# Rotary cross-attention, product-key expert lookup, ReLU attention and mixture of experts

A Trainium2 kernel in raw Bass, and a series of changes to it. Each change is traced through the code, then its result is given.

The first stage runs over eight batches, each with 64 units of eight head pairs by eight key tiles. PE makes scores, DVE clips them, ACT exponentiates them, and Pool and DVE share the denominator sums. The smaller products (transposed inputs, keys, queries, values, denominators, outputs) pass through two `ps_m` banks, counted by `misc_ready` and `misc_evicted`. Rotated keys go from `kraw` through `krope` on Pool and DVE to a high and low split in `ksplit`, where SP copies stack the halves. A later stage picks product-key experts on DVE with a counted chain of steps, then runs ReLU attention and the gated expert blocks; semaphores order all of it across engines.

## The inputs

The reference program's inputs, by name, type and shape:

~~~text
x: float32 [8, 512, 256]
ctx_1024: float32 [8, 1024, 256]
mask_1xSxS2_ff0: float32 [1, 512, 1024]
g_xattn: float32 [2]
g_ffn: float32 [2]
L0_xattn_cos: float32 [1024, 32]
L0_xattn_sin: float32 [1024, 32]
L0_xattn_ln_lat_g: float32 [256]
L0_xattn_ln_lat_b: float32 [256]
L0_xattn_ln_ctx_g: float32 [256]
L0_xattn_ln_ctx_b: float32 [256]
L0_xattn_Wq: float32 [256, 1024]
L0_xattn_Wkv: float32 [256, 2048]
L0_xattn_Wo: float32 [1024, 256]
L0_xattn_bo: float32 [256]
L0_ffn_Wq: float32 [4, 64, 256]
L0_ffn_bq: float32 [4, 64]
L0_ffn_gamma: float32 [4, 64]
L0_ffn_beta: float32 [4, 64]
L0_ffn_sk1: float32 [128, 32]
L0_ffn_sk2: float32 [128, 32]
L0_ffn_latents: float32 [4096, 64]
L0_ffn_W1: float32 [64, 128]
L0_ffn_W2: float32 [128, 512]
L1_xattn_kernel_q: float32 [1, 1, 256, 256]
L1_xattn_kernel_k: float32 [1, 1, 256, 256]
L1_xattn_kernel_v: float32 [1, 1, 256, 256]
L1_xattn_bias_q: float32 [256]
L1_xattn_bias_k: float32 [256]
L1_xattn_bias_v: float32 [256]
L1_ffn_router_DE: float32 [256, 8]
L1_ffn_w_in_shared_FD: float32 [512, 256]
L1_ffn_w_out_shared_DF: float32 [256, 512]
L1_ffn_w_swiglu_FD: float32 [512, 256]
L1_ffn_w_in_eDF: float32 [8, 256, 512]
L1_ffn_w_swiglu_eDF: float32 [8, 256, 512]
L1_ffn_w_out_eFD: float32 [8, 512, 256]
~~~

## The kernel

This version passes the check below. Parts that the changes do not touch are left out, as marked.

~~~python
from contextlib import ExitStack
import numpy as np
import concourse.bass as bass
import concourse.mybir as mybir
from concourse.alu_op_type import AluOpType as ALU
F32 = mybir.dt.float32
U32 = mybir.dt.uint32
F32R = mybir.dt.float32r
ACT = mybir.ActivationFunctionType
AX = mybir.AxisListType
P = 128
BATCH, SEQ, DIM, CTX = 8, 512, 256, 1024
HEADS, DHEAD = 16, 64
INNER = HEADS * DHEAD
DC = DIM // P
XT = SEQ // P
KT = CTX // P
PAIRS = HEADS // 2
HALF = 512
EPS = 1e-5
CLIP, SCALE = 11.0, DHEAD ** -0.5
class Shared:
    def __init__(self, nc, ctx):
        self.gate = ctx.enter_context(nc.sbuf_tensor("gate", [P, 4], F32))
        self.ident = ctx.enter_context(nc.sbuf_tensor("ident", [P, P], F32))
        self.eps = ctx.enter_context(nc.sbuf_tensor("epsilon", [P, 16], F32))
        self.mhalf = ctx.enter_context(nc.sbuf_tensor("minus_half", [P, 16], F32))
    def hold_residual(self, nc, ctx):
        self.x = ctx.enter_context(nc.sbuf_tensor("x_res", [P, BATCH, XT, DIM], F32))
UNITS = PAIRS * KT
SCORE_SLOTS, PROB_SLOTS = 2, 4
ADD_LAG = 2
POOL_TILES = KT // 2
DEN_AT, V_AT = 2, (4, 7)
RECIP_AT, RECIP_CUTS = (3, 4, 5), (0, 192, 352, SEQ)
ROPE_AT = 1
K_AT = 6
AV_LAG = 2
def attention_extras(i):
    t, kt = divmod(i, KT)
    out = []
    if t + 2 < PAIRS and kt == K_AT:
        out += [("k", t + 2, h) for h in range(2)]
    if t + 1 < PAIRS and kt == 2:
        out.append(("q", t + 1))
    if kt == DEN_AT and t >= 1:
        out.append(("den", t - 1))
    if t < 4 and kt in V_AT:
        out.append(("v", 2 * t + V_AT.index(kt), 1))
    return out
def attention_lead(i):
    return {UNITS - 4: [("ctxT", 0, 0)], UNITS - 3: [("ctxT", 1, 0), ("ctxT", 0, 1)],
            UNITS - 2: [("ctxT", 1, 1), ("latT", 0), ("latT", 1)],
            UNITS - 1: [("k", 0, 0), ("k", 0, 1), ("q", 0)]}.get(i, [])
LEAD_V = [("v", kt, 0) for kt in range(KT)]
BOUNDARY = LEAD_V[:3] + [("den", PAIRS - 1)] + LEAD_V[3:] + [("o", m) for m in range(XT // 2)]
BOUNDARY += [("k", 1, h) for h in range(2)]
BATCH_TAIL = [("den", PAIRS - 1)] + [("o", m) for m in range(XT // 2)]
def attention_misc():
    order = [name for i in range(UNITS) for name in attention_lead(i)] + BOUNDARY
# ... lines 61 to 63 left out
def rope_attention(nc, sh, d):
    MISC = attention_misc()
    NM = len(MISC)
    with ExitStack() as ctx:
        def sb(name, shape, dtype=F32):
            return ctx.enter_context(nc.sbuf_tensor("s1_" + name, shape, dtype))
        def sem(name):
            return ctx.enter_context(nc.semaphore(name))
# ... lines 72 to 96 left out
        ps_s = [ctx.enter_context(nc.psum_tensor(f"ps_scores{i}", [P, 2 * SEQ], F32)) for i in range(SCORE_SLOTS)]
        ps_av = [ctx.enter_context(nc.psum_tensor(f"ps_av{i}", [P, SEQ], F32)) for i in range(2)]
        ps_m = [ctx.enter_context(nc.psum_tensor(f"ps_misc{i}", [P, HALF], F32)) for i in range(2)]
# ... lines 100 to 133 left out
        N_LOADS = 10
        MB = NM // 2
# ... lines 136 to 149 left out
        def _(sp):
            sp.dma_start(wkv[:], d["wkv"].rearrange("(c p) n -> p c n", p=P)).then_inc(loaded, 16)
            for n, name in enumerate(("lat_g", "lat_b", "ctx_g", "ctx_b")):
                sp.dma_start(affine[:, n, :], d[name]).then_inc(loaded, 16)
            sp.dma_start(wq[:], d["wq"].rearrange("(c p) n -> p c n", p=P)).then_inc(loaded, 16)
            sp.dma_start(cosT[:], d["cosT"]).then_inc(loaded, 16)
            sp.dma_start(sinT[:], d["sinT"]).then_inc(loaded, 16)
            sp.dma_start(wo[:], d["wo"].rearrange("(t p) n -> p t n", p=P)).then_inc(loaded, 16)
            sp.dma_start(bo[:], d["bo"].to_broadcast([P, DIM])).then_inc(loaded, 16)
            def pair(b, t):
                g = b * PAIRS + t
# ... lines 161 to 168 left out
                slot = qsplit[:, t % 2].bitcast(F32)
                for half in range(2):
                    sp.dma_start(slot[DHEAD * half:DHEAD * (half + 1), 1], slot[DHEAD:P, 0]).then_inc(q_second, 16)
                sp.wait_ge(k_lo_ready, g + 1)
                sp.sem_inc(passed, 1)
                kslot, lo = ksplit[:, t % 2].bitcast(F32), klo[:].bitcast(F32)
                sp.dma_start(kslot[DHEAD:P, 0], lo[0:DHEAD]).then_inc(k_stacked, 16)
                sp.dma_start(kslot[0:DHEAD, 1], lo[DHEAD:P]).then_inc(k_stacked, 16)
                sp.wait_ge(q_second, 32 * (g + 1))
                sp.sem_inc(passed, 1)
                sp.dma_start(slot[DHEAD:P, 0], slot[0:DHEAD, 0]).then_inc(q_first, 16)
            def store(b):
                for m in range(XT // 2):
                    wait_evicted(sp, b, ("o", m))
                    sp.sem_inc(passed, 1)
# ... lines 184 to 195 left out
        def _(pool):
            pool.sem_inc(x_stored, 16)
            nc.gpsimd.dma_start(context[:], d["ctx"][0]).then_inc(ctx_loaded, 16)
            nc.gpsimd.dma_start(x_in[:], d["x"][0]).then_inc(x_loaded, 16)
            nc.gpsimd.memset(ident[:], 0.0).then_inc(zeroed, 1)
            nc.gpsimd.memset(eps[:], EPS).then_inc(zeroed, 1)
            nc.gpsimd.memset(mhalf[:], -0.5).then_inc(zeroed, 1)
            pool.wait_ge(zeroed, 3)
            nc.gpsimd.affine_select(out=ident[:], in_=ident[:], compare_op=ALU.not_equal, fill=1.0, base=0,
                                    pattern=[[-1, P]], channel_multiplier=1).then_inc(ident_ready, 1)
            def ctx_power(b):
                pool.wait_ge(ctx_stats, b + 1)
                nc.gpsimd.tensor_tensor(crs[:], cmv[:, :, 1], eps[:, 0:KT], ALU.add).then_inc(ctx_eps, 1)
                pool.wait_ge(ctx_eps, b + 1)
                nc.gpsimd.tensor_tensor(crs[:], crs[:], mhalf[:, 0:KT], ALU.pow).then_inc(ctx_rstd, 1)
            def x_power(b, n):
                pool.wait_ge(x_sums, 2 * b + n + 1)
                nc.gpsimd.tensor_tensor(xrs[:], xmv[:, :, 1], eps[:, 0:XT], ALU.add).then_inc(x_eps, 1)
                pool.wait_ge(x_eps, 2 * b + n + 1)
                nc.gpsimd.tensor_tensor(xrs[:], xrs[:], mhalf[:, 0:XT], ALU.pow).then_inc(x_rstd, 1)
            def rope_cos(b, t):
                for h in range(2):
                    wait_evicted(pool, b, ("k", t, h))
                nc.gpsimd.tensor_tensor(krope[:], kraw[:], cosT[:], ALU.mult).then_inc(rope_parts, 1)
            def rope_sin(b, t):
                pool.wait_ge(kswap_ready, 64 * (b * PAIRS + t + 1))
                nc.gpsimd.tensor_tensor(kswap[:], kswap[:], sinT[:], ALU.mult).then_inc(rope_parts, 1)
            def add(b, t, kt):
                count = (b * PAIRS + t) * POOL_TILES
                p = probs[:, (t * KT + kt) % PROB_SLOTS, :]
                pool.wait_ge(exp_done, b * UNITS + t * KT + kt + 1)
                if kt == 1:
                    if t >= 1:
                        pool.wait_ge(added, (b * PAIRS + t - 1) * (KT - POOL_TILES) + 1)
                    nc.gpsimd.tensor_tensor(pool_sum[:], probs[:, t * KT % PROB_SLOTS, :], p, ALU.add)\
                        .then_inc(pool_added, 2)
                else:
                    pool.wait_ge(pool_added, count + kt)
                    nc.gpsimd.tensor_tensor(pool_sum[:], pool_sum[:], p, ALU.add).then_inc(pool_added, 1)
            def batch(b, last):
                pool.wait_ge(x_stored, 16 * b + 16)
                pool.wait_ge(x_normed, 2 * b + 1)
                for j in range(XT):
                    ins = nc.gpsimd.tensor_tensor(x_acc[:, j, :], x_in[:, j, :], bo[:], ALU.add)
                ins.then_inc(x_biased, 1)
                if not last:
                    stop_until(pool, misc_ready, made(b, ("ctxT", 1, 1)))
                    stop_until(pool, x_biased, b + 1)
                    nc.gpsimd.dma_start(context[:], d["ctx"][b + 1]).then_inc(ctx_loaded, 16)
                    nc.gpsimd.dma_start(x_in[:], d["x"][b + 1]).then_inc(x_loaded, 16)
                for t in range(PAIRS):
                    for kt in range(1, POOL_TILES):
                        add(b, t, kt)
                    if t + 2 < PAIRS:
                        rope_cos(b, t + 2)
                        rope_sin(b, t + 2)
                    if not last:
                        if t == 1:
                            ctx_power(b + 1)
                        elif t == 3:
                            x_power(b + 1, 0)
                        elif t == 4:
                            x_power(b + 1, 1)
                if not last:
                    for t in range(2):
                        rope_cos(b + 1, t)
                        rope_sin(b + 1, t)
            ctx_power(0)
            x_power(0, 0)
            x_power(0, 1)
            pool.wait_ge(tables_ready, 1)
            for t in range(2):
                rope_cos(0, t)
                rope_sin(0, t)
            with pool.Fori(0, BATCH - 1) as b:
                batch(b, False)
            batch(BATCH - 1, True)
        @block.scalar
        def _(act):
            nc.scalar.dma_start(gate[:], d["gates"].to_broadcast([P, 4])).then_inc(gates_in, 16)
            act.wait_ge(gates_in, 16)
            nc.scalar.activation(gate[:], gate[:], ACT.Tanh).then_inc(gates_ready, 1)
            act.wait_ge(loaded, 16 * N_LOADS)
            def evict(b, name):
                n = MISC[name]
                act.wait_ge(misc_ready, made(b, name))
                src, kind = ps_m[n % 2], name[0]
                if kind == "ctxT":
                    _, c, h = name
                    ins = nc.scalar.activation(ctxT[:, c, h * HALF:(h + 1) * HALF], src[:], ACT.Identity,
                                               scale=affine[:, 2, c:c + 1], bias=affine[:, 3, c:c + 1])
                elif kind == "latT":
                    c = name[1]
                    ins = nc.scalar.activation(latT[:, c, :], src[:], ACT.Identity,
                                               scale=affine[:, 0, c:c + 1], bias=affine[:, 1, c:c + 1])
                elif kind == "v":
                    _, kt, h = name
                    ins = nc.scalar.copy(v[:, kt, h * HALF:(h + 1) * HALF], src[:])
                elif kind == "k":
                    ins = nc.scalar.copy(kraw[:, name[2] * HALF:(name[2] + 1) * HALF], src[:])
                else:
                    nc.scalar.copy(qsplit[:, name[1] % 2, 0, 0, :], src[:]).then_inc(q_hi_ready, 1)
                    return
                ins.then_inc(misc_evicted[n % 2], 1)
            def k_hi(b, t):
                act.wait_ge(krope_ready, b * PAIRS + t + 1)
                nc.scalar.copy(ksplit[:, t % 2, 0, :], krope[:]).then_inc(k_hi_ready, 1)
                nc.scalar.copy(ksplit[DHEAD:P, t % 2, 1, :], krope[DHEAD:P, :]).then_inc(k_second_ready, 1)
            def boundary(b):
                for name in BOUNDARY:
                    if name == ("k", 1, 0):
                        act.wait_ge(k_lo_ready, b * PAIRS + 1)
                    if name not in BATCH_TAIL:
                        evict(b, name)
                    if name == LEAD_V[-1]:
                        k_hi(b, 0)
            def batch(b, last):
                for i in range(UNITS):
                    t, kt = divmod(i, KT)
                    act.wait_ge(clipped, b * UNITS + i + 1)
                    p = probs[:, i % PROB_SLOTS, :]
                    nc.scalar.activation(p, p, ACT.Exp, scale=SCALE).then_inc(exp_done, 1)
                    for name in attention_extras(i):
                        if name[0] == "k":
                            act.wait_ge(k_lo_ready, b * PAIRS + t + 2)
                        if name[0] != "den":
                            evict(b, name)
                    if t + 1 < PAIRS and kt == ROPE_AT:
                        k_hi(b, t + 1)
                    if not last:
                        for name in attention_lead(i):
                            if name[0] == "k":
                                act.wait_ge(k_lo_ready, (b + 1) * PAIRS)
                            evict(b + 1, name)
                if not last:
                    boundary(b + 1)
# ... lines 332 to 339 left out
        def _(dve):
# ... lines 341 to 343 left out
            def ctx_tile_stats(b, kt):
                if kt == 0:
                    dve.wait_ge(ctx_loaded, 16 * b + 16)
                nc.vector.bn_stats(cst[:, kt, :], context[:, kt, :]).then_inc(prep_seq, 1)
                if kt == KT - 1:
# ... lines 349 to 359 left out
            def x_stats(b, n):
                if n == 0:
                    dve.wait_ge(x_loaded, 16 * b + 16)
                for j in range(XT):
                    src = lat[:, j, :] if n else x_in[:, j, :]
                    nc.vector.bn_stats(xst[:, j, :], src).then_inc(prep_seq, 1)
                stop_until(dve, prep_seq, b * PREP + KT + (n + 1) * XT)
                for j in range(XT):
                    ins = nc.vector.bn_aggr(xmv[:, j, :], xst[:, j, :])
                ins.then_inc(x_sums, 1)
            def x_norm(b, n):
                dve.wait_ge(x_rstd, 2 * b + n + 1)
                for j in range(XT):
                    src = lat[:, j, :] if n else x_in[:, j, :]
                    ins = nc.vector.tensor_scalar(lat[:, j, :], src, xmv[:, j, 0:1], xrs[:, j:j + 1],
                                                  ALU.subtract, ALU.mult)
                ins.then_inc(x_normed, 1)
            PREP = KT + 2 * XT
            def prepare_slot(b, i):
# ... lines 379 to 382 left out
                    ctx_tile_norm(b, kt)
                elif (t, kt) == (3, 0):
                    x_stats(b, 0)
                elif (t, kt) == (4, 2):
                    x_norm(b, 0)
                elif (t, kt) == (4, 6):
                    dve.wait_ge(x_normed, 2 * b + 1)
                    x_stats(b, 1)
                elif (t, kt) == (5, 7):
                    x_norm(b, 1)
            def q_lo(b, t):
                n = MISC[("q", t)]
                dve.wait_ge(q_hi_ready, b * PAIRS + t + 1)
                slot = qsplit[:, t % 2, 0]
                nc.vector.tensor_tensor(slot[:, 1, :], ps_m[n % 2][:], slot[:, 0, :],
                                        ALU.subtract).then_inc(misc_evicted[n % 2], 1)
            def rope_sum(b, t):
                dve.wait_ge(rope_parts, 2 * (b * PAIRS + t + 1))
                nc.vector.tensor_tensor(krope[:], krope[:], kswap[:], ALU.add).then_inc(krope_ready, 1)
            def k_lo(b, t):
                dve.wait_ge(k_hi_ready, b * PAIRS + t + 1)
                nc.vector.tensor_tensor(klo[:], krope[:], ksplit[:, t % 2, 0, :], ALU.subtract).then_inc(k_lo_ready, 1)
            def add(b, i):
                t, kt = divmod(i, KT)
                if kt < POOL_TILES:
                    return
                first = kt == POOL_TILES
                dve.wait_ge(exp_done, b * UNITS + i + 1)
                dve.wait_ge(*added_count(b, i - 1))
                nc.vector.tensor_tensor(psum[:], pool_sum[:] if first else psum[:],
                                        probs[:, i % PROB_SLOTS, :], ALU.add).then_inc(added, 1)
            def reciprocals(b, t, part):
                n = MISC[("den", t)]
                c = slice(RECIP_CUTS[part], RECIP_CUTS[part + 1])
                if part == 0:
                    dve.wait_ge(misc_ready, made(b, ("den", t)))
                ins = nc.vector.reciprocal(recip[:, c], ps_m[n % 2][:, c])
                if part == len(RECIP_AT) - 1:
                    ins.then_inc(misc_evicted[n % 2], 1)
            def normalise(b, t):
                wait_evicted(dve, b, ("den", t))
                dve.wait_ge(probs_used, b * UNITS + (t + 1) * KT)
                nc.vector.tensor_tensor(oT[:, t, :], ps_av[t % 2][:], recip[:], ALU.mult).then_inc(recip_ready, 1)
            def batch(b, last):
                for i in range(UNITS + ADD_LAG):
                    t, kt = divmod(i, KT)
                    if i < UNITS:
                        dve.wait_ge(scores_ready, b * UNITS + i + 1)
                        if i >= PROB_SLOTS:
                            dve.wait_ge(probs_used, b * UNITS + i - PROB_SLOTS + 1)
                            dve.wait_ge(*added_count(b, i - PROB_SLOTS))
                        nc.vector.tensor_scalar(probs[:, i % PROB_SLOTS, :], ps_s[i % SCORE_SLOTS][:],
                                                CLIP / SCALE, -CLIP / SCALE, ALU.min, ALU.max).then_inc(clipped, 1)
                    if i >= ADD_LAG:
                        add(b, i - ADD_LAG)
                    if i < UNITS and t + 1 < PAIRS:
                        if kt == 3:
                            q_lo(b, t + 1)
                        if kt == ROPE_AT:
                            rope_sum(b, t + 1)
                    if i < UNITS and t >= 1:
                        if kt == 6:
                            normalise(b, t - 1)
                        if kt in RECIP_AT:
                            reciprocals(b, t - 1, RECIP_AT.index(kt))
                    if i < UNITS and t + 1 < PAIRS and kt == ROPE_AT + 1:
                        k_lo(b, t + 1)
                    if i < UNITS and not last:
                        prepare_slot(b + 1, i)
                if not last:
                    q_lo(b + 1, 0)
                for part in range(len(RECIP_AT)):
                    reciprocals(b, PAIRS - 1, part)
                normalise(b, PAIRS - 1)
                if not last:
                    rope_sum(b + 1, 0)
                    k_lo(b + 1, 0)
                dve.wait_ge(x_biased, b + 1)
                for m in range(XT // 2):
                    n = MISC[("o", m)]
                    dve.wait_ge(misc_ready, made(b, ("o", m)))
                    x = x_acc[:, 2 * m:2 * m + 2, :].rearrange("p j n -> p (j n)")
                    nc.vector.scalar_tensor_tensor(x, ps_m[n % 2][:], gate[:, 0:1], x, ALU.mult,
                                                   ALU.add).then_inc(misc_evicted[n % 2], 1)
            for kt in range(KT):
                ctx_tile_stats(0, kt)
# ... lines 469 to 474 left out
            x_norm(0, 1)
            dve.wait_ge(loaded, 16 * N_LOADS)
            for q in (0, 2):
                nc.vector.tensor_scalar(sinT[32 * q:32 * q + 32, :], sinT[32 * q:32 * q + 32, :], -1.0, None,
                                        ALU.mult)
            dve.wait_ge(gates_ready, 1)
            nc.vector.tensor_scalar(bo[:], bo[:], gate[:, 0:1], None, ALU.mult).then_inc(tables_ready, 1)
            q_lo(0, 0)
            rope_sum(0, 0)
# ... lines 484 to 577 left out
            def batch(b, last):
                for i in range(UNITS + AV_LAG):
                    if i < UNITS:
                        scores(b, i)
                        for name in attention_extras(i):
                            extra(b, name)
                        for name in attention_lead(i):
                            if last:
                                skip(b + 1, name)
                            else:
                                extra(b + 1, name)
                    if i >= AV_LAG:
                        values(b, i - AV_LAG)
                for name in BOUNDARY:
                    if name in BATCH_TAIL:
                        extra(b, name)
                    elif not last:
                        extra(b + 1, name)
                    else:
                        skip(b + 1, name)
# ... lines 598 to 609 left out
class RowNorm:
    def __init__(self, nc, ctx, sh, name, sem):
        def sb(part, shape):
            return ctx.enter_context(nc.sbuf_tensor(f"{name}_{part}", shape, F32))
# ... lines 614 to 642 left out
KEY_HEADS, D_QUERY, SUBKEYS, D_LATENT, D_HIDDEN = 4, 64, 128, 64, 128
EXPERTS = 4096
TOP = 8
PICKS = KEY_HEADS * TOP
QC = KEY_HEADS * D_QUERY // P
ET = EXPERTS // P
class KeyState:
    def __init__(self, nc, ctx):
        self.scale = ctx.enter_context(nc.sbuf_tensor("keys_scale", [P, QC], F32))
        self.shift = ctx.enter_context(nc.sbuf_tensor("keys_shift", [P, QC], F32))
def key_queries(nc, sh, ks, d, sem):
    with ExitStack() as ctx:
        def sb(name, shape):
            return ctx.enter_context(nc.sbuf_tensor("s2_" + name, shape, F32))
# ... lines 657 to 666 left out
        ps_t = [ctx.enter_context(nc.psum_tensor(f"s2_ps_t{c}", [P, HALF], F32)) for c in range(DC)]
        ps_q = [ctx.enter_context(nc.psum_tensor(f"s2_ps_q{c}", [P, HALF], F32)) for c in range(QC)]
        ps_x = ctx.enter_context(nc.psum_tensor("s2_ps_x", [P, XT, D_HIDDEN], F32))
        ps_h = [ctx.enter_context(nc.psum_tensor(f"s2_ps_h{c}", [P, 4, D_HIDDEN], F32)) for c in range(2)]
# ... lines 671 to 680 left out
        N_LOADS = 5
# ... lines 682 to 804 left out
LISTS = 2 * KEY_HEADS
GROUPS = XT * KEY_HEADS
HALVES = 2 * XT
HP = PICKS // 2
MOE, FF = 8, 512
FT = FF // P
BLOCKS = (MOE + 1) * FT
LOGIT_SLOTS = 4
FIRST_HALF = 3
# ... lines 814 to 819 left out
GATES_AT = 2
TAIL = 4
# ... lines 822 to 850 left out
def keys_and_layer1(nc, sh, ks, d, sem):
    with ExitStack() as ctx:
        def sb(name, shape, dt=F32):
            return ctx.enter_context(nc.sbuf_tensor("s3_" + name, shape, dt))
# ... lines 855 to 892 left out
        ps_m = [ctx.enter_context(nc.psum_tensor(f"s3_ps_m{c}", [P, HALF], F32)) for c in range(2)]
        ps_o = ctx.enter_context(nc.psum_tensor("s3_ps_o", [P, XT, DIM], F32))
        ps_a = [ctx.enter_context(nc.psum_tensor(f"s3_ps_a{c}", [P, HALF], F32)) for c in range(2)]
        ps_b = [ctx.enter_context(nc.psum_tensor(f"s3_ps_b{c}", [P, HALF], F32)) for c in range(2)]
# ... lines 897 to 920 left out
        N_LOADS, N_KEY_LOADS = 11, 5
        FIRST, LOOP, LAST = orders()
# ... lines 923 to 959 left out
            def batch(b, o, first):
                if o is LOOP:
                    stop_until(sp, used, HALVES * (b + 1))
                    sp.dma_start(qn[:], d["q_dram"][b + 1]).then_inc(q_loaded, 16)
                    sp.dma_start(proj[:], d["proj_dram"][b + 1]).then_inc(q_loaded, 16)
                for e in range(2):
                    expert_weights(b, e, first)
                if not first:
                    stop_until(sp, moe_out, b)
                    sp.dma_start(d["out"][b - 1], x_res[:, b - 1]).then_inc(stored, 16)
                if o is LOOP:
                    stop_until(sp, misc_made, o.made(b, ("v", KT // 2 - 1)))
                    sp.dma_start(ctxT[:], d["ctxT"][b + 1]).then_inc(ctx_loaded, 16)
                wait_out(sp, o, b, ("gatesT",))
                sp.sem_inc(passed, 1)
                sp.dma_start(d["gates_dram"], gatesT[:]).then_inc(gates_stored, 16)
                stop_until(sp, gates_stored, 16 * (b + 1))
                for e in range(MOE):
                    if e >= 2:
                        stop_until(sp, xg_ready, MOE * b + e - 1)
                    sp.dma_start(gates_all[:, e % 2, :],
                                 d["gates_dram"][e:e + 1, :].to_broadcast([P, SEQ])).then_inc(gates_in[e % 2], 16)
                    if e >= 2:
                        expert_weights(b, e, False)
# ... lines 984 to 1053 left out
            def batch(b, o):
                keys = o is LOOP
                if keys:
                    queries(b + 1)
                for name in o.names[:o.no[("q", DC - 1)] + 1 + (2 * QC if keys else 0)]:
                    if name[0] != "v":
                        take(o, b, name, b + 1)
                    if name == ("q", DC - 1):
                        for n in range(KT // 2):
                            wait_out(act, o, b, ("v", n))
                            v = vp[:, 2 * n:2 * n + 2, :].rearrange("p t n -> p (t n)")
                            nc.scalar.activation(v, v, ACT.Relu).then_inc(relued, 1)
                act.wait_ge(av_ready, KT * (b + 1))
                nc.scalar.activation(attn, ps_o[:].rearrange("p j n -> p (j n)"), ACT.Relu).then_inc(attn_out, 1)
                if keys:
                    for m in range(DC):
                        for h in range(2):
                            take(o, b, ("k", m, h))
                    exponentials(b + 1)
                for c in range(DC):
                    take(o, b, ("xT", 1, c))
                wait_out(act, o, b, ("router",))
                nc.scalar.activation(sig[:], rs[:], ACT.Sigmoid).then_inc(sig_ready, 1)
                for n in range(BLOCKS + TAIL):
                    if n == GATES_AT:
                        take(o, b, ("gatesT",))
                    if n < BLOCKS:
                        act.wait_ge(a_ready, b * BLOCKS + n + 1)
                        if n >= 2:
                            act.wait_ge(h_ready, b * BLOCKS + n - 1)
                        nc.scalar.activation(act_in[:, n % 2, :], ps_a[n % 2][:], ACT.Silu).then_inc(a_out, 1)
                    if keys and (half := half_step(n)) and half[1] == 1:
                        gelu(b + 1, half[0])
                    if keys and (j := tile_at(n, 1)) is not None:
                        take(o, b, ("accT", j))
# ... lines 1089 to 1109 left out
        def _(dve):
# ... lines 1111 to 1113 left out
            CHOICE_STEPS, ROUTE_STEPS = 11, 4
# ... lines 1115 to 1125 left out
            def choose(kb, piece, tile=None):
# ... lines 1127 to 1130 left out
                place = pick[:, 0:2 * n_g * TOP, :]
                def step(n, ins):
                    ins.then_inc(steps, 1)
                    stop_until(dve, steps, choices(kb, tile) * CHOICE_STEPS + n)
# ... lines 1135 to 1148 left out
                                            ALU.subtract).then_inc(diffs, 1)
                    step(3, ins)
                elif piece == 3:
                    nc.vector.tensor_scalar(digit[:, gs, 0, :], top_at[:, gs], 3, None, ALU.logical_shift_right)
                    step(4, nc.vector.tensor_scalar(digit[:, gs, 1, :], top_at[:, gs], 7, None, ALU.bitwise_and))
                    flat = digit[:, gs].rearrange("p g s k -> p (g s k)")
                    step(5, nc.vector.tensor_tensor(place, flat.unsqueeze(2).to_broadcast([P, 2 * n_g * TOP, TOP]),
                                                    digits[:].unsqueeze(1).to_broadcast([P, 2 * n_g * TOP, TOP]),
                                                    ALU.is_equal))
                elif piece == 4:
                    place4 = place.rearrange("p (l k) a -> p l k a", k=TOP)
                    at = best_at[:, js].rearrange("p j l a -> p (j l) a").unsqueeze(2)\
                        .to_broadcast([P, 2 * n_g, TOP, TOP])
                    step(6, nc.vector.tensor_tensor(place4, place4, at, ALU.mult))
                elif piece == 5:
                    step(7, nc.vector.tensor_reduce(part[:, gs].rearrange("p g s k -> p (g s k)"), place, AX.X, ALU.add))
                elif piece == 6:
                    step(8, nc.vector.scalar_tensor_tensor(expert[:, gs], part[:, gs, 0, :], float(SUBKEYS),
                                                           part[:, gs, 1, :], ALU.mult, ALU.add))
                    nc.vector.tensor_scalar(expert_at[:, picks], expert[:, gs].rearrange("p g k -> p (g k)"),
                                            float(EXPERTS - 1), None, ALU.min).then_inc(experts, 1)
                else:
                    dve.wait_ge(exps, choices(kb, tile) + 1)
                    step(9, nc.vector.tensor_reduce(prob_sum[:, gs], prob[:, gs], AX.X, ALU.add))
                    step(10, nc.vector.reciprocal(prob_sum[:, gs], prob_sum[:, gs]))
                    step(11, nc.vector.tensor_tensor(
                        prob[:, gs], prob[:, gs], prob_sum[:, gs].unsqueeze(2).to_broadcast([P, n_g, TOP]), ALU.mult))
            def combine(kb, u, quarter):
                n, done = u % 2, (HALVES * kb + u) * 3
                r = rows[:, n]
                if quarter == 0:
                    dve.wait_ge(gathered[n], 16 * HP * (HALVES // 2 * kb + u // 2 + 1))
                    nc.vector.tensor_tensor(prod[:].rearrange("p (k f) -> p k f", f=D_HIDDEN), r,
                                            proj[:, u // 2, :].unsqueeze(1).to_broadcast([P, HP, D_HIDDEN]),
                                            ALU.mult).then_inc(weighed, 1)
                elif quarter == 1:
                    dve.wait_ge(weighed, done + 1)
                    nc.vector.tensor_reduce(dots[:, n, :], prod[:].rearrange("p (k f) -> p k f", f=D_HIDDEN), AX.X,
                                            ALU.add).then_inc(dotted, 1)
                elif quarter == 2:
                    dve.wait_ge(gelued, HALVES * kb + u + 1)
                    w = prob[:].rearrange("p g k -> p (g k)")[:, u * HP:(u + 1) * HP]
                    nc.vector.tensor_tensor(dots[:, n, :], acts[:, n, :], w, ALU.mult).then_inc(weighed, 1)
                    dve.wait_ge(weighed, done + 2)
                    nc.vector.tensor_tensor(r, r, dots[:, n, :].unsqueeze(2).to_broadcast([P, HP, D_HIDDEN]),
                                            ALU.mult).then_inc(weighed, 1)
                else:
                    dve.wait_ge(weighed, done + 3)
                    nc.vector.tensor_reduce(acc[:, u % 4, :], r.rearrange("p k f -> p f k"), AX.X,
                                            ALU.add).then_inc(used, 1)
            def add_keys(o, b, kb, j):
                name = ("keys", j)
                wait_made(dve, o, b, name)
# ... lines 1202 to 1204 left out
            def route(o, b):
                def step(n, ins):
                    ins.then_inc(route_steps, 1)
                    stop_until(dve, route_steps, b * ROUTE_STEPS + n)
# ... lines 1209 to 1225 left out
                dve.wait_ge(sig_ready, b + 1)
                nc.vector.tensor_tensor(gates[:], gates[:], sig[:], ALU.mult).then_inc(gates_ready, 1)
            def gated(b, e):
                dve.wait_ge(gates_in[e % 2], 16 * (MOE // 2 * b + e // 2 + 1))
                nc.vector.tensor_tensor(xg[:, e % 2], xT[:], gates_all[:, e % 2, :].unsqueeze(1)
                                        .to_broadcast([P, DC, SEQ]), ALU.mult).then_inc(xg_ready, 1)
            def add_v_bias(o, b, n):
                name = ("v", n)
                wait_made(dve, o, b, name)
                nc.vector.tensor_tensor(vp[:, 2 * n:2 * n + 2, :].rearrange("p t n -> p (t n)"),
                                        ps_m[o.bank(name)][:], bv[:].rearrange("p t n -> p (t n)"),
                                        ALU.add).then_inc(misc_out[o.bank(name)], 1)
            def batch(b, o, before, b_before):
                keys = o is LOOP
                stop_until(dve, misc_out[before.bank(("keys", XT - 1))], before.out(b_before, ("keys", XT - 1)))
                norm.statistics(dve, 2 * b, b)
                if isinstance(b, int) and b == 0:
                    dve.wait_ge(loaded, 16 * N_LOADS)
                for n in range(2):
                    add_v_bias(o, b, n)
                norm.apply(dve, 2 * b, b)
# ... lines 1247 to 1251 left out
                for kt in range(KT):
# ... lines 1253 to 1255 left out
                    nc.vector.scalar_tensor_tensor(logits[:, kt % LOGIT_SLOTS, :], ps_a[kt % 2][:], 0.0,
                                                   maskT[:, kt, :], ALU.max, ALU.add).then_inc(s_out, 1)
                    if keys and kt < 2:
                        lists(o, b, b + 1, 2 + kt)
# ... lines 1260 to 1262 left out
                x = x_res[:, b].rearrange("p j n -> p (j n)")
                nc.vector.scalar_tensor_tensor(x, attn, gate[:, 1:2], x, ALU.mult, ALU.add).then_inc(x_done, 1)
                stop_until(dve, x_done, b + 1)
                norm.statistics(dve, 2 * b + 1, b)
# ... lines 1267 to 1272 left out
                for n in range(BLOCKS + TAIL):
                    if n < BLOCKS:
# ... lines 1275 to 1280 left out
                        nc.vector.tensor_tensor(hid[:, n % 2, :], act_in[:, n % 2, :], ps_b[n % 2][:],
                                                ALU.mult).then_inc(h_ready, 1)
                    elif n == BLOCKS:
                        dve.wait_ge(h_used, (b + 1) * BLOCKS)
                        nc.vector.scalar_tensor_tensor(x, ps_o[:].rearrange("p j n -> p (j n)"), gate[:, 3:4], x,
                                                       ALU.mult, ALU.add).then_inc(moe_out, 1)
                    if keys and (half := half_step(n)):
                        combine(b + 1, *half)
                    if keys and (j := tile_at(n, 2)) is not None:
                        add_keys(o, b, b + 1, j)
            for j in range(XT):
                lists(FIRST, 0, 0, j)
                for piece in range(8):
                    choose(0, piece, j)
            for u in range(HALVES):
                for quarter in range(4):
                    combine(0, u, quarter)
                if u % 2:
# ... lines 1299 to 1302 left out
            batch(BATCH - 1, LAST, LOOP, BATCH - 2)
        @block.tensor
        def _(pe):
            def make(o, b, name, kb=None):
                kind, k = name[0], o.bank(name)
                pe.wait_ge(misc_out[k], o.free(b, name))
                out = ps_m[k]
                if kind == "s":
                    _, j, c = name
                    if (j, c) == (0, 0):
                        pe.wait_ge(qn_ready, QC * (kb + 1))
                    ins = nc.tensor.matmul(out[:], qn[:, c, j * P:(j + 1) * P], subkeys[:], start=True, stop=True)
                elif kind == "accT":
                    j = name[1]
                    pe.wait_ge(used, HALVES * kb + 2 * j + 2)
                    for h in range(2):
                        ins = nc.tensor.matmul(out[:, 0:P], acc[:, (2 * j + h) % 4, :], ident[:], start=h == 0,
# ... lines 1320 to 1379 left out
            def batch(b, o):
                keys = o is LOOP
                for name in o.names[:o.no[("q", DC - 1)] + 1 + (2 * QC if keys else 0)]:
                    if name == ("xT", 0, 0):
                        pe.wait_ge(norm.ready, 2 * b + 1)
                    if name == ("q", 0):
                        for n in (2, 3):
                            wait_out(pe, o, b, ("v", n))
                    make(o, b, name, b + 1)
                for c in range(DC):
                    wait_out(pe, o, b, ("q", c))
                for kt in range(KT + 1):
                    if kt < KT:
                        if kt >= 2:
                            pe.wait_ge(s_out, KT * b + kt - 1)
                        for c in range(DC):
                            ins = nc.tensor.matmul(ps_a[kt % 2][:], kp[:, c, kt * P:(kt + 1) * P], qp[:, c, :],
                                                   start=c == 0, stop=c == DC - 1)
                        ins.then_inc(s_ready, 1)
                    if kt >= 1:
                        k = kt - 1
                        pe.wait_ge(relued, KT // 2 * b + k // 2 + 1)
                        pe.wait_ge(s_out, KT * b + k + 1)
                        summed(lambda j: logits[:, k % LOGIT_SLOTS, j * P:(j + 1) * P], vp[:, k, :], k,
                               KT - 1).then_inc(av_ready, 1)
                if keys:
                    pe.wait_ge(ctx_loaded, 16 * (b + 2))
                    for m in range(DC):
                        for h in range(2):
                            make(o, b, ("k", m, h))
                pe.wait_ge(norm.ready, 2 * b + 2)
                for c in range(DC):
                    make(o, b, ("xT", 1, c))
                for c in range(DC):
                    wait_out(pe, o, b, ("xT", 1, c))
                make(o, b, ("router",))
                for n in range(BLOCKS + TAIL):
                    if n == GATES_AT:
                        make(o, b, ("gatesT",))
                    if n < BLOCKS:
                        expert_products(b, n)
                    if 1 <= n <= BLOCKS:
                        expert_sums(b, n - 1)
                    if keys and (j := tile_at(n, 1)) is not None:
                        make(o, b, ("accT", j), b + 1)
                    if keys and (j := tile_at(n, 2)) is not None:
                        make(o, b, ("keys", j))
            pe.wait_ge(keys_loaded, 16 * N_KEY_LOADS)
            for name in FIRST.names:
                if name == ("k", 0, 0):
                    pe.wait_ge(loaded, 16 * N_LOADS)
                    pe.wait_ge(ctx_loaded, 16)
                make(FIRST, 0, name, 0)
            with pe.Fori(0, BATCH - 1) as b:
                batch(b, LOOP)
            batch(BATCH - 1, LAST)
def program(nc, d):
    with ExitStack() as ctx:
        def sem(name):
            return ctx.enter_context(nc.semaphore(name))
        d["x_dram"] = nc.dram_tensor("x_after_attention", [BATCH, P, XT, DIM], F32).ap()
        d["table"] = nc.dram_tensor("hidden_table", [EXPERTS, D_HIDDEN], F32).ap()
        d["q_dram"] = nc.dram_tensor("keys_queries", [BATCH, P, QC, SEQ], F32).ap()
        d["proj_dram"] = nc.dram_tensor("keys_projections", [BATCH, P, XT, D_HIDDEN], F32).ap()
        d["gates_dram"] = nc.dram_tensor("gates_by_expert", [MOE, SEQ], F32).ap()
# ... lines 1445 to 1455 left out
def layout(a):
# ... lines 1457 to 1459 left out
    return {
# ... lines 1461 to 1465 left out
        "cosT": np.tile(a[x0 + "cos"].T, (P // (DHEAD // 2), 1)),
        "sinT": np.tile(a[x0 + "sin"].T, (P // (DHEAD // 2), 1)),
# ... lines 1468 to 1483 left out
def kernel(**inputs):
# ... lines 1485 to 1488 left out
    for name, a in layout({k: np.asarray(v) for k, v in inputs.items()}).items():
        a = np.ascontiguousarray(a)
        arrays["in_" + name] = a
        d[name] = nc.dram_tensor("in_" + name, a.shape, mybir.dt.from_np(a.dtype), kind="ExternalInput").ap()
    d["out"] = nc.dram_tensor("out", (BATCH, P, XT, DIM), F32, kind="ExternalOutput").ap()
# ... lines 1494 to 1497 left out
~~~

## The check

Each version is built for the chip and then run in the instruction-level simulator with its race detector on. The run must end, and the outputs must be finite and agree with the reference within bounds. A version can fail by a data race (a PSUM bank conflict among them), a semaphore race, a deadlock, NaN or inf, wrong values, a read of memory that it has not written, or a refusal by the build. The simulator fills memory that was never written with NaN and refuses most reads of bytes that still belong to an earlier tile.

## Change 1, to the kernel above

~~~diff
--- before.py
+++ after.py
@@ -32,9 +32,9 @@
 ADD_LAG = 2
 POOL_TILES = KT // 2
 DEN_AT, V_AT = 2, (4, 7)
-RECIP_AT, RECIP_CUTS = (3, 4, 5), (0, 192, 352, SEQ)
-ROPE_AT = 1
-K_AT = 6
+RECIP_AT = (3, 4, 5, 6)
+ROPE_AT = 2
+K_AT = 5
 AV_LAG = 2
 def attention_extras(i):
     t, kt = divmod(i, KT)
@@ -49,9 +49,9 @@
         out.append(("v", 2 * t + V_AT.index(kt), 1))
     return out
 def attention_lead(i):
-    return {UNITS - 4: [("ctxT", 0, 0)], UNITS - 3: [("ctxT", 1, 0), ("ctxT", 0, 1)],
-            UNITS - 2: [("ctxT", 1, 1), ("latT", 0), ("latT", 1)],
-            UNITS - 1: [("k", 0, 0), ("k", 0, 1), ("q", 0)]}.get(i, [])
+    return {UNITS - 4: [("ctxT", 0, 0), ("ctxT", 1, 0)], UNITS - 3: [("ctxT", 0, 1), ("ctxT", 1, 1)],
+            UNITS - 2: [("latT", 0), ("latT", 1), ("k", 0, 0)],
+            UNITS - 1: [("k", 0, 1), ("q", 0)]}.get(i, [])
 LEAD_V = [("v", kt, 0) for kt in range(KT)]
 BOUNDARY = LEAD_V[:3] + [("den", PAIRS - 1)] + LEAD_V[3:] + [("o", m) for m in range(XT // 2)]
 BOUNDARY += [("k", 1, h) for h in range(2)]
@@ -222,16 +222,15 @@
                 nc.gpsimd.tensor_tensor(kswap[:], kswap[:], sinT[:], ALU.mult).then_inc(rope_parts, 1)
             def add(b, t, kt):
                 count = (b * PAIRS + t) * POOL_TILES
-                p = probs[:, (t * KT + kt) % PROB_SLOTS, :]
                 pool.wait_ge(exp_done, b * UNITS + t * KT + kt + 1)
                 if kt == 1:
                     if t >= 1:
                         pool.wait_ge(added, (b * PAIRS + t - 1) * (KT - POOL_TILES) + 1)
-                    nc.gpsimd.tensor_tensor(pool_sum[:], probs[:, t * KT % PROB_SLOTS, :], p, ALU.add)\
-                        .then_inc(pool_added, 2)
+                    nc.gpsimd.tensor_tensor(pool_sum[:], probs[:, 0, :], probs[:, 1, :], ALU.add).then_inc(pool_added, 2)
                 else:
                     pool.wait_ge(pool_added, count + kt)
-                    nc.gpsimd.tensor_tensor(pool_sum[:], pool_sum[:], p, ALU.add).then_inc(pool_added, 1)
+                    nc.gpsimd.tensor_tensor(pool_sum[:], pool_sum[:], probs[:, kt % PROB_SLOTS, :],
+                                            ALU.add).then_inc(pool_added, 1)
             def batch(b, last):
                 pool.wait_ge(x_stored, 16 * b + 16)
                 pool.wait_ge(x_normed, 2 * b + 1)
@@ -307,7 +306,7 @@
                         act.wait_ge(k_lo_ready, b * PAIRS + 1)
                     if name not in BATCH_TAIL:
                         evict(b, name)
-                    if name == LEAD_V[-1]:
+                    if name == LEAD_V[3]:
                         k_hi(b, 0)
             def batch(b, last):
                 for i in range(UNITS):
@@ -383,12 +382,12 @@
                     ctx_tile_norm(b, kt)
                 elif (t, kt) == (3, 0):
                     x_stats(b, 0)
+                elif (t, kt) == (4, 0):
+                    x_norm(b, 0)
                 elif (t, kt) == (4, 2):
-                    x_norm(b, 0)
-                elif (t, kt) == (4, 6):
                     dve.wait_ge(x_normed, 2 * b + 1)
                     x_stats(b, 1)
-                elif (t, kt) == (5, 7):
+                elif (t, kt) == (5, 0):
                     x_norm(b, 1)
             def q_lo(b, t):
                 n = MISC[("q", t)]
@@ -413,7 +412,7 @@
                                         probs[:, i % PROB_SLOTS, :], ALU.add).then_inc(added, 1)
             def reciprocals(b, t, part):
                 n = MISC[("den", t)]
-                c = slice(RECIP_CUTS[part], RECIP_CUTS[part + 1])
+                c = slice(part * SEQ // len(RECIP_AT), (part + 1) * SEQ // len(RECIP_AT))
                 if part == 0:
                     dve.wait_ge(misc_ready, made(b, ("den", t)))
                 ins = nc.vector.reciprocal(recip[:, c], ps_m[n % 2][:, c])
@@ -441,21 +440,24 @@
                         if kt == ROPE_AT:
                             rope_sum(b, t + 1)
                     if i < UNITS and t >= 1:
-                        if kt == 6:
+                        if kt in RECIP_AT and t < PAIRS - 1:
+                            reciprocals(b, t - 1, RECIP_AT.index(kt))
+                        if kt == 4 and t == PAIRS - 1:
+                            for part in range(len(RECIP_AT)):
+                                reciprocals(b, t - 1, part)
+                        elif kt == 7:
                             normalise(b, t - 1)
-                        if kt in RECIP_AT:
-                            reciprocals(b, t - 1, RECIP_AT.index(kt))
                     if i < UNITS and t + 1 < PAIRS and kt == ROPE_AT + 1:
                         k_lo(b, t + 1)
                     if i < UNITS and not last:
                         prepare_slot(b + 1, i)
                 if not last:
                     q_lo(b + 1, 0)
+                    rope_sum(b + 1, 0)
                 for part in range(len(RECIP_AT)):
                     reciprocals(b, PAIRS - 1, part)
                 normalise(b, PAIRS - 1)
                 if not last:
-                    rope_sum(b + 1, 0)
                     k_lo(b + 1, 0)
                 dve.wait_ge(x_biased, b + 1)
                 for m in range(XT // 2):
~~~

The change moves reciprocals, normalise, rope, x_norm and key steps to other units, splits reciprocals into four parts and reorders the batch boundary. Two things are to be checked: whether rope_sum(b + 1, 0) can finish before reciprocals(b, PAIRS - 1, part) has run, and whether the ps_m bank that ("k", t + 2, h) takes at kt 5 is released without needing scores of a later unit.

`rope_sum(b + 1, 0)` waits for `rope_parts`. Pool's `rope_cos(b + 1, 0)` waits for the evictions of `("k", 0, 0)` and `("k", 0, 1)`, which `attention_lead` puts at UNITS - 2 and UNITS - 1. PE makes both before it enters `BOUNDARY`, and ACT copies both before `boundary(b + 1)`. These steps need nothing of `("den", PAIRS - 1)`, so the new order closes no circle here.

In batch 0, pair 1, PE makes `("den", 0)` at unit 10, `("v", 2, 1)` at unit 12 and `("k", 3, 0)` at unit 13. With two alternating banks, the key takes the bank of the denominator. That bank is released under `if part == len(RECIP_AT) - 1:`, now part 3, at kt 6 of the pair, which is unit 14.

DVE enters unit 14 only when `scores_ready` is 15. PE issues `scores(b, 14)` after the extras of unit 13, and the Trainium skill's TensorE page says matmuls start in program order. So PE waits for DVE's part 3, DVE waits for PE's scores, and ACT waits at unit 13 for the same key: a deadlock.

Verdict: it deadlocks.

Result: the version deadlocked.

~~~text
DeadlockException: Deadlock detected!
simulate(): machine quiescent with 30 timeline(s) still parked — deadlock:
  Core 0: PE waits for ACT, ACT waits for PE.
  The program has branches, so an instruction said to be still to come may never run.
  Core 0: PE is stuck at I-3400 (Matmult, kernel.py:524): misc_evicted0 (Sem120) is 15 and must be >= 16. ACT I-1054 (TensorCopy, kernel.py:294) adds 1 on each pass of its loop, and ACT is stuck in that loop at I-1113; 55 more instructions would add to it.
  Core 0: ACT is stuck at I-1113 (TensorCopy, kernel.py:294): misc_ready (Sem119) is 30 and must be >= 31. PE I-3227 (Matmult, kernel.py:529) adds 1 on 
~~~

## Change 2, to the kernel above

~~~diff
--- before.py
+++ after.py
@@ -33,7 +33,7 @@
 POOL_TILES = KT // 2
 DEN_AT, V_AT = 2, (4, 7)
 RECIP_AT, RECIP_CUTS = (3, 4, 5), (0, 192, 352, SEQ)
-ROPE_AT = 1
+ROPE_AT = 2
 K_AT = 6
 AV_LAG = 2
 def attention_extras(i):
@@ -49,9 +49,9 @@
         out.append(("v", 2 * t + V_AT.index(kt), 1))
     return out
 def attention_lead(i):
-    return {UNITS - 4: [("ctxT", 0, 0)], UNITS - 3: [("ctxT", 1, 0), ("ctxT", 0, 1)],
-            UNITS - 2: [("ctxT", 1, 1), ("latT", 0), ("latT", 1)],
-            UNITS - 1: [("k", 0, 0), ("k", 0, 1), ("q", 0)]}.get(i, [])
+    return {UNITS - 4: [("ctxT", 0, 0), ("ctxT", 1, 0)], UNITS - 3: [("ctxT", 0, 1), ("ctxT", 1, 1)],
+            UNITS - 2: [("latT", 0), ("latT", 1), ("k", 0, 0)],
+            UNITS - 1: [("k", 0, 1), ("q", 0)]}.get(i, [])
 LEAD_V = [("v", kt, 0) for kt in range(KT)]
 BOUNDARY = LEAD_V[:3] + [("den", PAIRS - 1)] + LEAD_V[3:] + [("o", m) for m in range(XT // 2)]
 BOUNDARY += [("k", 1, h) for h in range(2)]
@@ -222,16 +222,15 @@
                 nc.gpsimd.tensor_tensor(kswap[:], kswap[:], sinT[:], ALU.mult).then_inc(rope_parts, 1)
             def add(b, t, kt):
                 count = (b * PAIRS + t) * POOL_TILES
-                p = probs[:, (t * KT + kt) % PROB_SLOTS, :]
                 pool.wait_ge(exp_done, b * UNITS + t * KT + kt + 1)
                 if kt == 1:
                     if t >= 1:
                         pool.wait_ge(added, (b * PAIRS + t - 1) * (KT - POOL_TILES) + 1)
-                    nc.gpsimd.tensor_tensor(pool_sum[:], probs[:, t * KT % PROB_SLOTS, :], p, ALU.add)\
-                        .then_inc(pool_added, 2)
+                    nc.gpsimd.tensor_tensor(pool_sum[:], probs[:, 0, :], probs[:, 1, :], ALU.add).then_inc(pool_added, 2)
                 else:
                     pool.wait_ge(pool_added, count + kt)
-                    nc.gpsimd.tensor_tensor(pool_sum[:], pool_sum[:], p, ALU.add).then_inc(pool_added, 1)
+                    nc.gpsimd.tensor_tensor(pool_sum[:], pool_sum[:], probs[:, kt % PROB_SLOTS, :],
+                                            ALU.add).then_inc(pool_added, 1)
             def batch(b, last):
                 pool.wait_ge(x_stored, 16 * b + 16)
                 pool.wait_ge(x_normed, 2 * b + 1)
@@ -307,7 +306,7 @@
                         act.wait_ge(k_lo_ready, b * PAIRS + 1)
                     if name not in BATCH_TAIL:
                         evict(b, name)
-                    if name == LEAD_V[-1]:
+                    if name == LEAD_V[3]:
                         k_hi(b, 0)
             def batch(b, last):
                 for i in range(UNITS):
@@ -383,12 +382,12 @@
                     ctx_tile_norm(b, kt)
                 elif (t, kt) == (3, 0):
                     x_stats(b, 0)
+                elif (t, kt) == (4, 0):
+                    x_norm(b, 0)
                 elif (t, kt) == (4, 2):
-                    x_norm(b, 0)
-                elif (t, kt) == (4, 6):
                     dve.wait_ge(x_normed, 2 * b + 1)
                     x_stats(b, 1)
-                elif (t, kt) == (5, 7):
+                elif (t, kt) == (5, 0):
                     x_norm(b, 1)
             def q_lo(b, t):
                 n = MISC[("q", t)]
@@ -441,21 +440,24 @@
                         if kt == ROPE_AT:
                             rope_sum(b, t + 1)
                     if i < UNITS and t >= 1:
-                        if kt == 6:
+                        if kt in RECIP_AT and t < PAIRS - 1:
+                            reciprocals(b, t - 1, RECIP_AT.index(kt))
+                        if kt == 4 and t == PAIRS - 1:
+                            for part in range(len(RECIP_AT)):
+                                reciprocals(b, t - 1, part)
+                        elif kt == 7:
                             normalise(b, t - 1)
-                        if kt in RECIP_AT:
-                            reciprocals(b, t - 1, RECIP_AT.index(kt))
                     if i < UNITS and t + 1 < PAIRS and kt == ROPE_AT + 1:
                         k_lo(b, t + 1)
                     if i < UNITS and not last:
                         prepare_slot(b + 1, i)
                 if not last:
                     q_lo(b + 1, 0)
+                    rope_sum(b + 1, 0)
                 for part in range(len(RECIP_AT)):
                     reciprocals(b, PAIRS - 1, part)
                 normalise(b, PAIRS - 1)
                 if not last:
-                    rope_sum(b + 1, 0)
                     k_lo(b + 1, 0)
                 dve.wait_ge(x_biased, b + 1)
                 for m in range(XT // 2):
~~~

The change moves rope, normalise and x_norm steps to other units, regroups attention_lead, runs the reciprocals that fall in the last pair's units together and reorders the batch boundary. Two things are to be checked: whether the den bank of ps_m that ("ctxT", 1, 0) reuses at UNITS - 4 is released without needing a later unit's scores, and whether rope_sum(b + 1, 0) can finish before reciprocals(b, PAIRS - 1, part) has run.

PE makes `("den", 6)` at unit 58, then `("ctxT", 0, 0)` and `("ctxT", 1, 0)` at unit 60, so the second takes the denominator's bank. At `kt == 4 and t == PAIRS - 1`, unit 60, DVE runs parts 0, 1 and 2 together, and part 2 releases the bank. In batch 0, DVE's waits there are `misc_ready` for that denominator, made at unit 58, `scores_ready` 61, which `scores(b, 60)` supplies ahead of the leads, and `probs_used` 57, from `values(b, 56)` in PE's iteration 58. Pool's sum of units 56 and 57 needs `exp_done` 58 and `added` 25, the add of unit 52. Unit 61 is needed by none of these.

Pool's `rope_cos(b + 1, 0)` needs both halves of key 0, made at UNITS - 2 and UNITS - 1. ACT's copies of them wait for `k_lo_ready` at (b + 1) * 8, reached by `k_lo(b, 7)` in unit 51. `rope_sin` multiplies the swapped copy of that same key; the lines that make this copy are left out, but it cannot stand behind `store(b)`, because in the kernel above, which passes, DVE evicts `("o", m)` after `rope_sum(b + 1, 0)`. In PE's order `("den", PAIRS - 1)` comes fourth in `BOUNDARY`, behind all of this, so `rope_sum` ends without the reciprocals, and they follow it on DVE.

Verdict: it passes the check.

Result: the version passed the check.

## Change 3, on top of change 2

~~~diff
--- before.py
+++ after.py
@@ -177,6 +177,11 @@
                 sp.wait_ge(q_second, 32 * (g + 1))
                 sp.sem_inc(passed, 1)
                 sp.dma_start(slot[DHEAD:P, 0], slot[0:DHEAD, 0]).then_inc(q_first, 16)
+                sp.wait_ge(k_lo_ready, g + 1)
+                sp.sem_inc(passed, 1)
+                slot, lo = ksplit[:, t % 2].bitcast(F32), klo[:].bitcast(F32)
+                sp.dma_start(slot[DHEAD:P, 0], lo[0:DHEAD]).then_inc(k_stacked, 16)
+                sp.dma_start(slot[0:DHEAD, 1], lo[DHEAD:P]).then_inc(k_stacked, 16)
             def store(b):
                 for m in range(XT // 2):
                     wait_evicted(sp, b, ("o", m))
@@ -243,11 +248,11 @@
                     nc.gpsimd.dma_start(context[:], d["ctx"][b + 1]).then_inc(ctx_loaded, 16)
                     nc.gpsimd.dma_start(x_in[:], d["x"][b + 1]).then_inc(x_loaded, 16)
                 for t in range(PAIRS):
+                    if t + 1 < PAIRS:
+                        rope_cos(b, t + 1)
+                        rope_sin(b, t + 1)
                     for kt in range(1, POOL_TILES):
                         add(b, t, kt)
-                    if t + 2 < PAIRS:
-                        rope_cos(b, t + 2)
-                        rope_sin(b, t + 2)
                     if not last:
                         if t == 1:
                             ctx_power(b + 1)
@@ -256,16 +261,14 @@
                         elif t == 4:
                             x_power(b + 1, 1)
                 if not last:
-                    for t in range(2):
-                        rope_cos(b + 1, t)
-                        rope_sin(b + 1, t)
+                    rope_cos(b + 1, 0)
+                    rope_sin(b + 1, 0)
             ctx_power(0)
             x_power(0, 0)
             x_power(0, 1)
             pool.wait_ge(tables_ready, 1)
-            for t in range(2):
-                rope_cos(0, t)
-                rope_sin(0, t)
+            rope_cos(0, 0)
+            rope_sin(0, 0)
             with pool.Fori(0, BATCH - 1) as b:
                 batch(b, False)
             batch(BATCH - 1, True)
@@ -302,8 +305,6 @@
                 nc.scalar.copy(ksplit[DHEAD:P, t % 2, 1, :], krope[DHEAD:P, :]).then_inc(k_second_ready, 1)
             def boundary(b):
                 for name in BOUNDARY:
-                    if name == ("k", 1, 0):
-                        act.wait_ge(k_lo_ready, b * PAIRS + 1)
                     if name not in BATCH_TAIL:
                         evict(b, name)
                     if name == LEAD_V[3]:
~~~

The change adds a k_lo_ready wait and two ksplit copies at the end of pair, moves Pool's rope work to one pair ahead, and drops a wait in boundary. Two things are to be checked: whether rope_cos for pair 1 overwrites krope only after k_lo for pair 0 has read it, and whether the k_stacked increments per pair match the counts its waiters expect.

Pairs 2 to 7 keep `act.wait_ge(k_lo_ready, b * PAIRS + t + 2)` ahead of ACT's key copies, and `rope_cos` waits for those copies, so `krope` is read before it is rewritten. Pair 1 takes its key in `boundary`, where the line `act.wait_ge(k_lo_ready, b * PAIRS + 1)` is removed; pair 1 loses the wait that ordered it.

`pair` still holds its first block: two copies from `klo` into `kslot[DHEAD:P, 0]` and `kslot[0:DHEAD, 1]`, each adding 16 to `k_stacked`. The added block copies the same halves of `klo` to the same bytes of `ksplit[:, t % 2]`. Between the blocks SP waits for `q_second` at 32 * (g + 1) and for `k_lo_ready` at g + 1, which already held for the first block. Neither counts a `k_stacked` copy. The skill's DMA page says two DMAs on one queue are not ordered, so in pair 0 two unordered writes meet in `ksplit`: a data race.

Each pair also adds 64 where it added 32. That second fault lets a wait for 32 a pair pass early too, but the two blocks already overlap in pair 0, as soon as SP issues them.

Verdict: it fails with a data race.

Result: the version failed with a data race.

~~~text
RaceCondition: Single-core race (core 0)
WRITE(s1_k_split) without proper synchronization with prior op WRITE(s1_k_split) that updates k_stacked to 16, but this WRITE only waited on k_stacked >= 0. Both are SDMA packets (numbered per (queue, engine) ring, over the whole run, in the order their producers registered them): prior is packets on HWDGE queue of SP (qSPDynamicHW) engines 0,1,2,3,4,5,6,7,8,9,10,11,12,13,14,15 (#16 on engine 0); current is packets on HWDGE queue of SP (qSPDynamicHW) engines 0,1,2,3,4,5,6,7,8,9,10,11,12,13,14,15 (#19 on engine 0): same ring (engine 0), but no packet from #16 up to (not including) #19 carries D [cut]
[cut]
~~~

## Change 4, on top of change 2

~~~diff
--- before.py
+++ after.py
@@ -32,15 +32,14 @@
 ADD_LAG = 2
 POOL_TILES = KT // 2
 DEN_AT, V_AT = 2, (4, 7)
-RECIP_AT, RECIP_CUTS = (3, 4, 5), (0, 192, 352, SEQ)
-ROPE_AT = 2
-K_AT = 6
+RECIP_AT = (3, 4, 5, 6)
+ROPE_AT = 3
 AV_LAG = 2
 def attention_extras(i):
     t, kt = divmod(i, KT)
     out = []
-    if t + 2 < PAIRS and kt == K_AT:
-        out += [("k", t + 2, h) for h in range(2)]
+    if t + 1 < PAIRS and kt == 0:
+        out += [("k", t + 1, h) for h in range(2)]
     if t + 1 < PAIRS and kt == 2:
         out.append(("q", t + 1))
     if kt == DEN_AT and t >= 1:
@@ -54,7 +53,6 @@
             UNITS - 1: [("k", 0, 1), ("q", 0)]}.get(i, [])
 LEAD_V = [("v", kt, 0) for kt in range(KT)]
 BOUNDARY = LEAD_V[:3] + [("den", PAIRS - 1)] + LEAD_V[3:] + [("o", m) for m in range(XT // 2)]
-BOUNDARY += [("k", 1, h) for h in range(2)]
 BATCH_TAIL = [("den", PAIRS - 1)] + [("o", m) for m in range(XT // 2)]
 def attention_misc():
     order = [name for i in range(UNITS) for name in attention_lead(i)] + BOUNDARY
@@ -169,14 +167,14 @@
                 slot = qsplit[:, t % 2].bitcast(F32)
                 for half in range(2):
                     sp.dma_start(slot[DHEAD * half:DHEAD * (half + 1), 1], slot[DHEAD:P, 0]).then_inc(q_second, 16)
-                sp.wait_ge(k_lo_ready, g + 1)
-                sp.sem_inc(passed, 1)
-                kslot, lo = ksplit[:, t % 2].bitcast(F32), klo[:].bitcast(F32)
-                sp.dma_start(kslot[DHEAD:P, 0], lo[0:DHEAD]).then_inc(k_stacked, 16)
-                sp.dma_start(kslot[0:DHEAD, 1], lo[DHEAD:P]).then_inc(k_stacked, 16)
                 sp.wait_ge(q_second, 32 * (g + 1))
                 sp.sem_inc(passed, 1)
                 sp.dma_start(slot[DHEAD:P, 0], slot[0:DHEAD, 0]).then_inc(q_first, 16)
+                sp.wait_ge(k_lo_ready, g + 1)
+                sp.sem_inc(passed, 1)
+                slot, lo = ksplit[:, t % 2].bitcast(F32), klo[:].bitcast(F32)
+                sp.dma_start(slot[DHEAD:P, 0], lo[0:DHEAD]).then_inc(k_stacked, 16)
+                sp.dma_start(slot[0:DHEAD, 1], lo[DHEAD:P]).then_inc(k_stacked, 16)
             def store(b):
                 for m in range(XT // 2):
                     wait_evicted(sp, b, ("o", m))
@@ -243,11 +241,11 @@
                     nc.gpsimd.dma_start(context[:], d["ctx"][b + 1]).then_inc(ctx_loaded, 16)
                     nc.gpsimd.dma_start(x_in[:], d["x"][b + 1]).then_inc(x_loaded, 16)
                 for t in range(PAIRS):
+                    if t + 1 < PAIRS:
+                        rope_cos(b, t + 1)
+                        rope_sin(b, t + 1)
                     for kt in range(1, POOL_TILES):
                         add(b, t, kt)
-                    if t + 2 < PAIRS:
-                        rope_cos(b, t + 2)
-                        rope_sin(b, t + 2)
                     if not last:
                         if t == 1:
                             ctx_power(b + 1)
@@ -256,16 +254,14 @@
                         elif t == 4:
                             x_power(b + 1, 1)
                 if not last:
-                    for t in range(2):
-                        rope_cos(b + 1, t)
-                        rope_sin(b + 1, t)
+                    rope_cos(b + 1, 0)
+                    rope_sin(b + 1, 0)
             ctx_power(0)
             x_power(0, 0)
             x_power(0, 1)
             pool.wait_ge(tables_ready, 1)
-            for t in range(2):
-                rope_cos(0, t)
-                rope_sin(0, t)
+            rope_cos(0, 0)
+            rope_sin(0, 0)
             with pool.Fori(0, BATCH - 1) as b:
                 batch(b, False)
             batch(BATCH - 1, True)
@@ -302,8 +298,6 @@
                 nc.scalar.copy(ksplit[DHEAD:P, t % 2, 1, :], krope[DHEAD:P, :]).then_inc(k_second_ready, 1)
             def boundary(b):
                 for name in BOUNDARY:
-                    if name == ("k", 1, 0):
-                        act.wait_ge(k_lo_ready, b * PAIRS + 1)
                     if name not in BATCH_TAIL:
                         evict(b, name)
                     if name == LEAD_V[3]:
@@ -316,7 +310,7 @@
                     nc.scalar.activation(p, p, ACT.Exp, scale=SCALE).then_inc(exp_done, 1)
                     for name in attention_extras(i):
                         if name[0] == "k":
-                            act.wait_ge(k_lo_ready, b * PAIRS + t + 2)
+                            act.wait_ge(k_lo_ready, b * PAIRS + t + 1)
                         if name[0] != "den":
                             evict(b, name)
                     if t + 1 < PAIRS and kt == ROPE_AT:
@@ -412,7 +406,7 @@
                                         probs[:, i % PROB_SLOTS, :], ALU.add).then_inc(added, 1)
             def reciprocals(b, t, part):
                 n = MISC[("den", t)]
-                c = slice(RECIP_CUTS[part], RECIP_CUTS[part + 1])
+                c = slice(part * SEQ // len(RECIP_AT), (part + 1) * SEQ // len(RECIP_AT))
                 if part == 0:
                     dve.wait_ge(misc_ready, made(b, ("den", t)))
                 ins = nc.vector.reciprocal(recip[:, c], ps_m[n % 2][:, c])
@@ -1292,8 +1286,11 @@
                         add_keys(o, b, b + 1, j)
             for j in range(XT):
                 lists(FIRST, 0, 0, j)
-                for piece in range(8):
+                for piece in range(7):
                     choose(0, piece, j)
+                if j >= 1:
+                    choose(0, 7, j - 1)
+            choose(0, 7, XT - 1)
             for u in range(HALVES):
                 for quarter in range(4):
                     combine(0, u, quarter)
~~~

The change produces keys one pair ahead instead of two, splits reciprocals into four parts, and delays piece 7 of each first-batch choose by one tile. Two things are to be checked: whether rope_cos(b, t + 1) overwrites krope only after k_lo(b, t) has read it, and whether steps reaches each count that choose waits for in the new order of pieces.

At kt 0 of pair t, ACT passes `act.wait_ge(k_lo_ready, b * PAIRS + t + 1)` before it evicts `("k", t + 1, h)`. That count is reached when `k_lo(b, t)` has finished reading `krope`. Pool's `rope_cos(b, t + 1)` waits for the evictions of both halves before it writes `krope`. For pair 0 of the next batch the lead's wait is (b + 1) * PAIRS, which is `k_lo(b, 7)`. This place holds.

In `choose`, `step` adds 1 to `steps` and then stops DVE until `choices(kb, tile) * CHOICE_STEPS + n`, with `CHOICE_STEPS` 11. Steps 1 to 8 lie in pieces 0 to 6, and steps 9, 10 and 11 in piece 7. For tile 0 the loop now runs `range(7)`, so `steps` stands at 8 when tile 1 begins.

Tile 1 is the second round, so `choices(0, 1)` is 1. Its `step(1)` raises `steps` to 9 and then waits for 1 * 11 + 1 = 12. The three missing increments come from `choose(0, 7, j - 1)` for tile 0, which stands behind all seven pieces of tile 1 on DVE. DVE therefore waits for instructions of its own that it has yet to reach: a deadlock.

Verdict: it deadlocks.

Result: the version deadlocked.

~~~text
DeadlockException: Deadlock detected!
simulate(): machine quiescent with 38 timeline(s) still parked — deadlock:
  Core 0: DVE waits for an instruction of its own.
  The program has branches, so an instruction said to be still to come may never run.
  Core 0: DVE is stuck at I-7285 (EventSemaphore, just before kernel.py:1139): choice_steps (Sem184) is 9 and must be >= 12. DVE I-7289 (Max, kernel.py:1139) would ad
~~~
